# Re-blocking the batch into 256/384/384, with a finer gather ring, paced kernel-weight loads and filler matmuls

A Trainium2 kernel in raw Bass, reviewed for correctness before it was run.

## The reference

~~~python
import numpy as np
import jax
import jax.numpy as jnp
def _softmax(x, axis=-1):
    return jax.nn.softmax(x, axis=axis)
def _gelu(x):
    return jax.nn.gelu(x, approximate=True)
def _silu(x):
    return jax.nn.silu(x)
def _sigmoid(x):
    return jax.nn.sigmoid(x)
def _layernorm(x, axis=-1, eps=1e-05):
    m = jnp.mean(x, axis=axis, keepdims=True)
    v = jnp.var(x, axis=axis, keepdims=True)
    return (x - m) / jnp.sqrt(v + eps)
def _scatter_add(tgt, idx, src, axis=0):
    return tgt.at[idx].add(src)
def _segment_sum(src, seg, n):
    return jax.ops.segment_sum(src, seg, n)
kernel_name = 'mk_dlrm_tower_d1_rec_r8_90793b'
def setup_inputs(seed: int=0):
    np.random.seed(seed)
    _w = jnp.asarray
    def _rec_inputs():
        import jax
        import jax.numpy as jnp
        _tk = jax.random.key(seed)
        dense_ctx = jax.random.normal(jax.random.fold_in(_tk, 190), (1024, 16), jnp.float32)
        ids = jnp.stack([jax.random.randint(jax.random.fold_in(_tk, 200 + f), (1024,), 0, v, jnp.int32) for f, v in enumerate([1250, 12500, 12500, 1250, 125000, 1250, 1000, 12500, 12500, 1250, 12500, 1250, 125000, 125000, 1000, 1000, 12500, 1000, 12500, 1000, 12500, 1000, 1250, 1000, 1250, 1250, 1000, 1000, 1250, 1000, 1000, 1000])], axis=1)
        tbl_0 = 0.05 * jax.random.normal(jax.random.fold_in(_tk, 500 + 0), (1250, 64), jnp.float32)
        tbl_1 = 0.05 * jax.random.normal(jax.random.fold_in(_tk, 500 + 1), (12500, 64), jnp.float32)
        tbl_2 = 0.05 * jax.random.normal(jax.random.fold_in(_tk, 500 + 2), (12500, 64), jnp.float32)
        tbl_3 = 0.05 * jax.random.normal(jax.random.fold_in(_tk, 500 + 3), (1250, 64), jnp.float32)
        tbl_4 = 0.05 * jax.random.normal(jax.random.fold_in(_tk, 500 + 4), (125000, 64), jnp.float32)
        tbl_5 = 0.05 * jax.random.normal(jax.random.fold_in(_tk, 500 + 5), (1250, 64), jnp.float32)
        tbl_6 = 0.05 * jax.random.normal(jax.random.fold_in(_tk, 500 + 6), (1000, 64), jnp.float32)
        tbl_7 = 0.05 * jax.random.normal(jax.random.fold_in(_tk, 500 + 7), (12500, 64), jnp.float32)
        tbl_8 = 0.05 * jax.random.normal(jax.random.fold_in(_tk, 500 + 8), (12500, 64), jnp.float32)
        tbl_9 = 0.05 * jax.random.normal(jax.random.fold_in(_tk, 500 + 9), (1250, 64), jnp.float32)
        tbl_10 = 0.05 * jax.random.normal(jax.random.fold_in(_tk, 500 + 10), (12500, 64), jnp.float32)
        tbl_11 = 0.05 * jax.random.normal(jax.random.fold_in(_tk, 500 + 11), (1250, 64), jnp.float32)
        tbl_12 = 0.05 * jax.random.normal(jax.random.fold_in(_tk, 500 + 12), (125000, 64), jnp.float32)
        tbl_13 = 0.05 * jax.random.normal(jax.random.fold_in(_tk, 500 + 13), (125000, 64), jnp.float32)
        tbl_14 = 0.05 * jax.random.normal(jax.random.fold_in(_tk, 500 + 14), (1000, 64), jnp.float32)
        tbl_15 = 0.05 * jax.random.normal(jax.random.fold_in(_tk, 500 + 15), (1000, 64), jnp.float32)
        tbl_16 = 0.05 * jax.random.normal(jax.random.fold_in(_tk, 500 + 16), (12500, 64), jnp.float32)
        tbl_17 = 0.05 * jax.random.normal(jax.random.fold_in(_tk, 500 + 17), (1000, 64), jnp.float32)
        tbl_18 = 0.05 * jax.random.normal(jax.random.fold_in(_tk, 500 + 18), (12500, 64), jnp.float32)
        tbl_19 = 0.05 * jax.random.normal(jax.random.fold_in(_tk, 500 + 19), (1000, 64), jnp.float32)
        tbl_20 = 0.05 * jax.random.normal(jax.random.fold_in(_tk, 500 + 20), (12500, 64), jnp.float32)
        tbl_21 = 0.05 * jax.random.normal(jax.random.fold_in(_tk, 500 + 21), (1000, 64), jnp.float32)
        tbl_22 = 0.05 * jax.random.normal(jax.random.fold_in(_tk, 500 + 22), (1250, 64), jnp.float32)
        tbl_23 = 0.05 * jax.random.normal(jax.random.fold_in(_tk, 500 + 23), (1000, 64), jnp.float32)
        tbl_24 = 0.05 * jax.random.normal(jax.random.fold_in(_tk, 500 + 24), (1250, 64), jnp.float32)
        tbl_25 = 0.05 * jax.random.normal(jax.random.fold_in(_tk, 500 + 25), (1250, 64), jnp.float32)
        tbl_26 = 0.05 * jax.random.normal(jax.random.fold_in(_tk, 500 + 26), (1000, 64), jnp.float32)
        tbl_27 = 0.05 * jax.random.normal(jax.random.fold_in(_tk, 500 + 27), (1000, 64), jnp.float32)
        tbl_28 = 0.05 * jax.random.normal(jax.random.fold_in(_tk, 500 + 28), (1250, 64), jnp.float32)
        tbl_29 = 0.05 * jax.random.normal(jax.random.fold_in(_tk, 500 + 29), (1000, 64), jnp.float32)
        tbl_30 = 0.05 * jax.random.normal(jax.random.fold_in(_tk, 500 + 30), (1000, 64), jnp.float32)
        tbl_31 = 0.05 * jax.random.normal(jax.random.fold_in(_tk, 500 + 31), (1000, 64), jnp.float32)
        _rk = jax.random.fold_in(_tk, 7)
        W_top1 = 0.0441942 * jax.random.normal(jax.random.fold_in(_tk, 801), (512, 512), jnp.float32)
        W_top2 = 0.0441942 * jax.random.normal(jax.random.fold_in(_tk, 802), (512, 256), jnp.float32)
        W_top3 = 0.0625 * jax.random.normal(jax.random.fold_in(_tk, 803), (256, 1), jnp.float32)
        b_top1 = jnp.zeros((512,), jnp.float32)
        b_top2 = jnp.zeros((256,), jnp.float32)
        return (dense_ctx, ids, tbl_0, tbl_1, tbl_2, tbl_3, tbl_4, tbl_5, tbl_6, tbl_7, tbl_8, tbl_9, tbl_10, tbl_11, tbl_12, tbl_13, tbl_14, tbl_15, tbl_16, tbl_17, tbl_18, tbl_19, tbl_20, tbl_21, tbl_22, tbl_23, tbl_24, tbl_25, tbl_26, tbl_27, tbl_28, tbl_29, tbl_30, tbl_31, W_top1, b_top1, W_top2, b_top2, W_top3)
    dense_ctx, ids, tbl_0, tbl_1, tbl_2, tbl_3, tbl_4, tbl_5, tbl_6, tbl_7, tbl_8, tbl_9, tbl_10, tbl_11, tbl_12, tbl_13, tbl_14, tbl_15, tbl_16, tbl_17, tbl_18, tbl_19, tbl_20, tbl_21, tbl_22, tbl_23, tbl_24, tbl_25, tbl_26, tbl_27, tbl_28, tbl_29, tbl_30, tbl_31, W_top1, b_top1, W_top2, b_top2, W_top3 = _rec_inputs()
    def _L0_rec_setup():
        import jax, jax.numpy as jnp
        import numpy as np
        BATCH = 256
        NUM_FIELDS = 32
        EMBED = 64
        NPAIRS = NUM_FIELDS * (NUM_FIELDS - 1) // 2
        ROW, COL = np.triu_indices(NUM_FIELDS, k=1)
        ROW = jnp.asarray(ROW)
        COL = jnp.asarray(COL)
        key = jax.random.key(seed)
        k1, k2 = jax.random.split(key)
        emb_inputs = jax.random.normal(k1, (BATCH, NUM_FIELDS, EMBED), dtype=jnp.float32)
        fan_in = NPAIRS * EMBED
        fan_out = EMBED * EMBED
        std = float(np.sqrt(2.0 / (fan_in + fan_out)))
        kernel = jax.random.normal(k2, (EMBED, NPAIRS, EMBED), dtype=jnp.float32) * std
        return {'emb_inputs': emb_inputs, 'kernel': kernel}
    _L0_rec_all = _L0_rec_setup()
    _L0_rec_in = {k: v for k, v in _L0_rec_all.items() if k in ('kernel',)}
    del _L0_rec_all
    return {'dense_ctx': dense_ctx, 'ids': ids, 'tbl_0': tbl_0, 'tbl_1': tbl_1, 'tbl_2': tbl_2, 'tbl_3': tbl_3, 'tbl_4': tbl_4, 'tbl_5': tbl_5, 'tbl_6': tbl_6, 'tbl_7': tbl_7, 'tbl_8': tbl_8, 'tbl_9': tbl_9, 'tbl_10': tbl_10, 'tbl_11': tbl_11, 'tbl_12': tbl_12, 'tbl_13': tbl_13, 'tbl_14': tbl_14, 'tbl_15': tbl_15, 'tbl_16': tbl_16, 'tbl_17': tbl_17, 'tbl_18': tbl_18, 'tbl_19': tbl_19, 'tbl_20': tbl_20, 'tbl_21': tbl_21, 'tbl_22': tbl_22, 'tbl_23': tbl_23, 'tbl_24': tbl_24, 'tbl_25': tbl_25, 'tbl_26': tbl_26, 'tbl_27': tbl_27, 'tbl_28': tbl_28, 'tbl_29': tbl_29, 'tbl_30': tbl_30, 'tbl_31': tbl_31, 'W_top1': W_top1, 'b_top1': b_top1, 'W_top2': W_top2, 'b_top2': b_top2, 'W_top3': W_top3, 'L0_rec_kernel': _L0_rec_in['kernel']}
def reference(dense_ctx, ids, tbl_0, tbl_1, tbl_2, tbl_3, tbl_4, tbl_5, tbl_6, tbl_7, tbl_8, tbl_9, tbl_10, tbl_11, tbl_12, tbl_13, tbl_14, tbl_15, tbl_16, tbl_17, tbl_18, tbl_19, tbl_20, tbl_21, tbl_22, tbl_23, tbl_24, tbl_25, tbl_26, tbl_27, tbl_28, tbl_29, tbl_30, tbl_31, W_top1, b_top1, W_top2, b_top2, W_top3, L0_rec_kernel):
    import jax
    import jax.numpy as jnp
    def _L0_rec_ref(emb_inputs, kernel):
        import jax, jax.numpy as jnp
        import numpy as np
        BATCH = 256
        NUM_FIELDS = 32
        EMBED = 64
        NPAIRS = NUM_FIELDS * (NUM_FIELDS - 1) // 2
        ROW, COL = np.triu_indices(NUM_FIELDS, k=1)
        ROW = jnp.asarray(ROW)
        COL = jnp.asarray(COL)
        p = emb_inputs[:, ROW]
        q = emb_inputs[:, COL]
        kp = jnp.einsum('bpj,ipj->bpi', p, kernel)
        outputs = jnp.sum(kp * q, axis=-1)
        return outputs[:, None, :]
    e = jnp.stack([tbl_0[ids[:, 0]], tbl_1[ids[:, 1]], tbl_2[ids[:, 2]], tbl_3[ids[:, 3]], tbl_4[ids[:, 4]], tbl_5[ids[:, 5]], tbl_6[ids[:, 6]], tbl_7[ids[:, 7]], tbl_8[ids[:, 8]], tbl_9[ids[:, 9]], tbl_10[ids[:, 10]], tbl_11[ids[:, 11]], tbl_12[ids[:, 12]], tbl_13[ids[:, 13]], tbl_14[ids[:, 14]], tbl_15[ids[:, 15]], tbl_16[ids[:, 16]], tbl_17[ids[:, 17]], tbl_18[ids[:, 18]], tbl_19[ids[:, 19]], tbl_20[ids[:, 20]], tbl_21[ids[:, 21]], tbl_22[ids[:, 22]], tbl_23[ids[:, 23]], tbl_24[ids[:, 24]], tbl_25[ids[:, 25]], tbl_26[ids[:, 26]], tbl_27[ids[:, 27]], tbl_28[ids[:, 28]], tbl_29[ids[:, 29]], tbl_30[ids[:, 30]], tbl_31[ids[:, 31]]], axis=1)
    z = _L0_rec_ref(e, L0_rec_kernel)
    z = z.reshape(z.shape[0], -1)
    h = jnp.concatenate([z, dense_ctx], axis=1)
    h = jnp.maximum(h @ W_top1 + b_top1, 0.0)
    h = jnp.maximum(h @ W_top2 + b_top2, 0.0)
    y = h @ W_top3
    return y
_drawn_inputs = setup_inputs
def setup_inputs(seed=0):
    import zlib
    import numpy as np
    out = dict(_drawn_inputs(seed))
    spreads = {'b_top1': (0.0, 0.1), 'b_top2': (0.0, 0.1)}
    factors = {'tbl_0': 8.0,
     'tbl_1': 8.0,
     'tbl_2': 8.0,
     'tbl_3': 8.0,
     'tbl_4': 8.0,
     'tbl_5': 8.0,
     'tbl_6': 8.0,
     'tbl_7': 8.0,
     'tbl_8': 8.0,
     'tbl_9': 8.0,
     'tbl_10': 8.0,
     'tbl_11': 8.0,
     'tbl_12': 8.0,
     'tbl_13': 8.0,
     'tbl_14': 8.0,
     'tbl_15': 8.0,
     'tbl_16': 8.0,
     'tbl_17': 8.0,
     'tbl_18': 8.0,
     'tbl_19': 8.0,
     'tbl_20': 8.0,
     'tbl_21': 8.0,
     'tbl_22': 8.0,
     'tbl_23': 8.0,
     'tbl_24': 8.0,
     'tbl_25': 8.0,
     'tbl_26': 8.0,
     'tbl_27': 8.0,
     'tbl_28': 8.0,
     'tbl_29': 8.0,
     'tbl_30': 8.0,
     'tbl_31': 8.0,
     'L0_rec_kernel': 8.0}
    for name, (base, spread) in spreads.items():
        noise = np.random.default_rng([zlib.crc32(name.encode()), seed]).standard_normal(out[name].shape)
        drawn = base * np.exp(spread * noise) if base else spread * noise
        out[name] = jnp.asarray(drawn.astype(out[name].dtype))
    for name, factor in factors.items():
        out[name] = (out[name] * factor).astype(out[name].dtype)
    return out
~~~

## The kernel before

This version passed the check below.

~~~python
import numpy as np
import concourse.bass as bass
from concourse import mybir
from contextlib import ExitStack
BATCH, FIELDS, EMBED, DENSE = 1024, 32, 64, 16
PAIRS = FIELDS * (FIELDS - 1) // 2
HID1, HID2 = 512, 256
P = 128
TILES = FIELDS // 2
BLOCKS = [(0, 512), (512, 512)]
GB = 256
SUB = GB // P
PASSES = []
for tile in range(TILES):
    PASSES += [(tile, s) for s in range(tile)]
    if tile % 4 == 3:
        PASSES.append((tile, None))
NP = len(PASSES)
QUADS = NP // 2
SLOTS = 16
ZGROUPS = -(-QUADS // SLOTS)
DENSE_SLOT = QUADS % SLOTS
assert NP == 124 and ZGROUPS == 4 and 4 * 2 * (SLOTS - DENSE_SLOT) == DENSE
URING, PRING, NAT = 3, 8, 8
BURST = 4
KCHUNKS = [(0, 2), (2, 6), (6, 12), (12, 20)] + [(n, min(n + 8, NP)) for n in range(20, NP, 8)]
def self_tiles(tile):
    return (tile, tile - 3), (tile - 2, tile - 1)
def z_row(p, bank, half):
    q, first = divmod(p, 2)
    return q // SLOTS, 32 * (2 * first + bank) + 2 * (q % SLOTS) + half
STEPS = [(b, tile, at) for b, (start, size) in enumerate(BLOCKS) for tile in range(TILES) for at in range(start, start + size, GB)]
def last_step(b, tile):
    return max(i for i, (sb, st, _) in enumerate(STEPS) if (sb, st) == (b, tile))
LOOK_UP, FIRST_LOOK_UP = 5.0, 10.5
ROWS_COST, PASS_COST, SUM_COST = 0.35, 1.8e-3, 2.1e-3
def transposes_before():
    now, step, out = 0.0, 0, []
    for b, (_, size) in enumerate(BLOCKS):
        for p, (tile, _) in enumerate(PASSES):
            here = []
            while step < len(STEPS) and (step <= last_step(b, tile) or not here and FIRST_LOOK_UP + LOOK_UP * step <= now):
                now = max(now, FIRST_LOOK_UP + LOOK_UP * step) + ROWS_COST
                here.append(step)
                step += 1
            out.append(here)
            now += size * (PASS_COST + SUM_COST / 2)
    return out
STEPS_BEFORE = transposes_before()
def chunk_of(p):
    return next(n for n, (a, z) in enumerate(KCHUNKS) if a <= p < z)
def tower(nc, ids, tables, kern, dense, w1, b1, w2, b2, w3, out):
    f32, u32 = mybir.dt.float32, mybir.dt.uint32
    ALU, ACT = mybir.AluOpType, mybir.ActivationFunctionType
    with ExitStack() as ctx:
        def sb(name, shape, dt=f32):
            return ctx.enter_context(nc.sbuf_tensor(name, shape, dt))
        def pb(name, shape):
            return ctx.enter_context(nc.psum_tensor(name, shape, f32))
        def sem(name):
            return ctx.enter_context(nc.semaphore(name))
        k_sb = sb("k_sb", [P, NP * P])
        rows = sb("rows", [P, TILES, BATCH])
        nat = sb("nat", [P, NAT, SUB, P])
        prod = sb("prod", [P, PRING, 2, 512])
        zT = sb("zT", [P, ZGROUPS, BATCH])
        dense_sb = sb("dense_sb", [P, BATCH])
        w1_sb = sb("w1_sb", [P, ZGROUPS, HID1])
        w2_sb = sb("w2_sb", [P, HID1 // P, HID2])
        w3_sb = sb("w3_sb", [P, HID2 // P])
        b1_sb = sb("b1_sb", [P, HID1 // P])
        b2_sb = sb("b2_sb", [P, HID2 // P])
        y_sb = sb("y_sb", [P, BATCH // 4])
        ids_sb = sb("ids_sb", [P, BATCH // P * FIELDS], u32)
        ident = sb("ident", [P, P])
        sel = sb("sel", [P, 62])
        sel_dense = sb("sel_dense", [P, 4, 32])
        def h1T(g, cols):
            return k_sb[:, g * BATCH + cols.start:g * BATCH + cols.stop]
        def h2T(g, cols):
            return k_sb[:, (4 + g) * BATCH + cols.start:(4 + g) * BATCH + cols.stop]
        u_ps = pb("u_ps", [P, URING, 2, 512])
        t_ps = pb("t_ps", [P, GB])
        z_ps = pb("z_ps", [P, 512])
        def h_ps(n):
            return u_ps[:, n % 6 // 2, n % 2, :]
        ids_in, ident_zero, ident_ready = sem("ids_in"), sem("ident_zero"), sem("ident_ready")
        sel_zero, sel_ready = sem("sel_zero"), sem("sel_ready")
        gathered = [sem(f"gathered{s}") for s in range(NAT)]
        transposed, rows_ready = sem("transposed"), sem("rows_ready")
        k_in = [sem(f"k_in{n}") for n in range(len(KCHUNKS))]
        u_ready, prod_ready, summed, z_out = sem("u_ready"), sem("prod_ready"), sem("summed"), sem("z_out")
        dense_zero, dense_in, w1_in, w2_in, small_in = sem("dense_zero"), sem("dense_in"), sem("w1_in"), sem("w2_in"), sem("small_in")
        h1_ps_ready, h1_ready, h2_ps_ready, h2_ready = sem("h1_ps_ready"), sem("h1_ready"), sem("h2_ps_ready"), sem("h2_ready")
        y_ps_ready, y_ready, stored = sem("y_ps_ready"), sem("y_ready"), sem("stored")
        block = ctx.enter_context(nc.Block())
        @block.gpsimd
        def _(pool):
            nc.gpsimd.memset(ident[:], 0.0).then_inc(ident_zero, 1)
            pool.wait_ge(ident_zero, 1)
            nc.gpsimd.affine_select(out=ident[:], in_=ident[:], compare_op=ALU.not_equal, fill=1.0, base=0,
                                    pattern=[[-1, P]], channel_multiplier=1).then_inc(ident_ready, 1)
            pool.wait_ge(ids_in, 16)
            for i, (b, tile, at) in enumerate(STEPS):
                if i >= NAT:
                    pool.wait_ge(transposed, i - NAT + 1)
                for f in (2 * tile, 2 * tile + 1):
                    for s in range(SUB):
                        col = (at // P + s) * FIELDS + f
                        pool.indirect_dma_start(
                            nat[:, i % NAT, s, (f % 2) * EMBED:(f % 2 + 1) * EMBED], None, tables[f],
                            bass.IndirectOffsetOnAxis(ids_sb[:, col:col + 1], 0)).then_inc(gathered[i % NAT], 16)
            for s in range(NAT):
                pool.wait_ge(gathered[s], 64 * len(STEPS) // NAT)
        @block.sync
        def _(sp):
            sp.dma_start(ids_sb[:], ids).then_inc(ids_in, 16)
            for n, (a, z) in enumerate(KCHUNKS):
                sp.dma_start(k_sb[:, a * P:z * P], kern[:, a * P:z * P]).then_inc(k_in[n], 16)
            sp.wait_ge(dense_zero, 1)
            sp.dma_start(dense_sb[0:DENSE, :], dense).then_inc(dense_in, 16)
            sp.dma_start(w1_sb[:], w1).then_inc(w1_in, 16)
            sp.dma_start(w2_sb[:], w2).then_inc(w2_in, 16)
            sp.dma_start(w3_sb[:], w3).then_inc(small_in, 16)
            sp.dma_start(b1_sb[:], b1).then_inc(small_in, 16)
            sp.dma_start(b2_sb[:], b2).then_inc(small_in, 16)
            sp.wait_ge(y_ready, 4)
            sp.dma_start(out.rearrange("o (k n) -> (o k) n", k=4), y_sb[0:P:32, :]).then_inc(stored, 16)
            sp.wait_ge(stored, 16)
        @block.scalar
        def _(act):
            def rows_out(i):
                b, tile, at = STEPS[i]
                act.wait_ge(transposed, i + 1)
                nc.scalar.activation(rows[:, tile, at:at + GB], t_ps[:], ACT.Copy).then_inc(rows_ready, 1)
            def z_evacuate(b, g):
                start, size = BLOCKS[b]
                act.wait_ge(summed, b * QUADS + min(QUADS, (g + 1) * SLOTS))
                nc.scalar.activation(zT[:, g, start:start + size], z_ps[:, 0:size], ACT.Copy).then_inc(z_out, 1)
            for b in range(len(BLOCKS)):
                for p in range(NP):
                    for i in STEPS_BEFORE[b * NP + p]:
                        rows_out(i)
                    quads = (p + 1) // BURST * BURST // 2 - BURST // 2
                    if p % BURST == BURST - 1 and quads % SLOTS == 0 and quads > 0:
                        z_evacuate(b, quads // SLOTS - 1)
                    if p == BURST - 1 and b > 0:
                        z_evacuate(b - 1, ZGROUPS - 1)
            act.wait_ge(small_in, 48)
            def h1_out(n):
                m, cols = n % 4, slice(n // 4 * 512, (n // 4 + 1) * 512)
                act.wait_ge(h1_ps_ready, n + 1)
                nc.scalar.activation(h1T(m, cols), h_ps(n), ACT.Relu, bias=b1_sb[:, m:m + 1]).then_inc(h1_ready, 1)
            for n in range(3):
                h1_out(n)
            z_evacuate(len(BLOCKS) - 1, ZGROUPS - 1)
            for n in range(3, 8):
                h1_out(n)
            for n in range(4):
                m, cols = n % 2, slice(n // 2 * 512, (n // 2 + 1) * 512)
                act.wait_ge(h2_ps_ready, n + 1)
                nc.scalar.activation(h2T(m, cols), h_ps(8 + n), ACT.Relu, bias=b2_sb[:, m:m + 1]).then_inc(h2_ready, 1)
            act.wait_ge(y_ps_ready, 1)
            for k in (0, 2):
                nc.scalar.activation(y_sb[32 * k:32 * k + 1, :], h_ps(12)[32 * k:32 * k + 1, 0:GB], ACT.Copy).then_inc(y_ready, 1)
        @block.vector
        def _(dve):
            nc.vector.memset(sel[:], 0.0).then_inc(sel_zero, 1)
            nc.vector.memset(sel_dense[:], 0.0).then_inc(sel_zero, 1)
            nc.vector.memset(dense_sb[:], 0.0).then_inc(dense_zero, 1)
            dve.wait_ge(sel_zero, 2)
            nc.vector.memset(sel[0:EMBED, 30:31], 1.0).then_inc(sel_ready, 1)
            nc.vector.memset(sel[EMBED:P, 31:32], 1.0).then_inc(sel_ready, 1)
            dve.wait_ge(ident_ready, 1)
            for k in range(4):
                nc.vector.tensor_copy(sel_dense[:, k, 28:32], ident[:, 4 * k:4 * k + 4]).then_inc(sel_ready, 1)
            for b, (start, size) in enumerate(BLOCKS):
                cols = slice(start, start + size)
                for p, (tile, s) in enumerate(PASSES):
                    n = b * NP + p
                    u, to = u_ps[:, n % URING, :, 0:size], prod[:, n % PRING, :, 0:size]
                    dve.wait_ge(u_ready, n + 1)
                    if n >= PRING:
                        dve.wait_ge(summed, (n - PRING) // 2 + 1)
                    if s is not None:
                        op = nc.vector.tensor_tensor(to, u, rows[:, s:s + 1, cols].to_broadcast([P, 2, size]), ALU.mult)
                    else:
                        for bank, tiles in enumerate(self_tiles(tile)):
                            for half, t in enumerate(tiles):
                                part = slice(EMBED * half, EMBED * (half + 1))
                                op = nc.vector.tensor_tensor(to[part, bank, :], u[part, bank, :], rows[part, t, cols], ALU.mult)
                    op.then_inc(prod_ready, 1)
            dve.wait_ge(y_ps_ready, 1)
            for k in (1, 3):
                nc.vector.tensor_copy(y_sb[32 * k:32 * k + 1, :], h_ps(12)[32 * k:32 * k + 1, 0:GB]).then_inc(y_ready, 1)
        @block.tensor
        def _(pe):
            def transpose(i):
                pe.wait_ge(gathered[i % NAT], 64 * (i // NAT + 1))
                if i > 0:
                    pe.wait_ge(rows_ready, i)
                for s in range(SUB):
                    op = nc.tensor.transpose(t_ps[:, s * P:(s + 1) * P], nat[:, i % NAT, s, :], ident[:])
                op.then_inc(transposed, 1)
            def interact(b, p):
                start, size = BLOCKS[b]
                (tile, s), n, cols = PASSES[p], b * NP + p, slice(start, start + size)
                if n >= URING:
                    pe.wait_ge(prod_ready, n - URING + 1)
                pe.wait_ge(rows_ready, last_step(b, tile) + 1)
                if b == 0 and p == KCHUNKS[chunk_of(p)][0]:
                    pe.wait_ge(k_in[chunk_of(p)], 16)
                u = u_ps[:, n % URING, :, 0:size]
                if s is not None:
                    for h in range(2):
                        part = slice(EMBED * h, EMBED * (h + 1))
                        op = nc.tensor.matmul(u[:, h, :], k_sb[part, p * P:(p + 1) * P], rows[part, tile, cols], start=True, stop=True)
                else:
                    (t3, t0), (t1, t2) = self_tiles(tile)
                    for turn, pair in enumerate((((0, t0, 1, 0), (1, t1, 0, 1)), ((0, t2, 1, 1), (1, t3, 0, 0)))):
                        w = slice(p * P + EMBED * turn, p * P + EMBED * (turn + 1))
                        for h, t, to, bank in pair:
                            part, into = slice(EMBED * h, EMBED * (h + 1)), slice(EMBED * to, EMBED * (to + 1))
                            op = nc.tensor.matmul(u[into, bank, :], k_sb[part, w], rows[part, t, cols], start=True, stop=True)
                op.then_inc(u_ready, 1)
            def add_up(b, q):
                start, size = BLOCKS[b]
                g, slot = divmod(q, SLOTS)
                if slot == 0 and (b, g) != (0, 0):
                    pe.wait_ge(z_out, b * ZGROUPS + g)
                if q == (ZGROUPS - 1) * SLOTS:
                    if b == 0:
                        pe.wait_ge(dense_in, 16)
                    for k in range(4):
                        nc.tensor.matmul(z_ps[32 * k:32 * k + 32, 0:size], sel_dense[:, k, :], dense_sb[:, start:start + size],
                                         start=True, stop=False)
                n = b * NP + 2 * q
                pe.wait_ge(prod_ready, n + 2)
                for k in range(4):
                    op = nc.tensor.matmul(z_ps[32 * k:32 * k + 32, 0:size], sel[:, 30 - 2 * slot:62 - 2 * slot],
                                          prod[:, (n + k // 2) % PRING, k % 2, 0:size],
                                          start=slot == 0 and g < ZGROUPS - 1, stop=slot == SLOTS - 1 or q == QUADS - 1)
                op.then_inc(summed, 1)
            pe.wait_ge(ident_ready, 1)
            pe.wait_ge(sel_ready, 6)
            for b in range(len(BLOCKS)):
                for p in range(NP):
                    for i in STEPS_BEFORE[b * NP + p]:
                        transpose(i)
                    interact(b, p)
                    if p % BURST == BURST - 1:
                        for q in range((p + 1) // 2 - BURST, (p + 1) // 2 - BURST // 2):
                            if q >= 0:
                                add_up(b, q)
                            elif b > 0:
                                add_up(b - 1, QUADS + q)
            def h1_product(n):
                m, cols = n % 4, slice(n // 4 * 512, (n // 4 + 1) * 512)
                for g in range(ZGROUPS):
                    op = nc.tensor.matmul(h_ps(n), w1_sb[:, g, m * P:(m + 1) * P], zT[:, g, cols], start=g == 0, stop=g == ZGROUPS - 1)
                op.then_inc(h1_ps_ready, 1)
            last = len(BLOCKS) - 1
            pe.wait_ge(w1_in, 16)
            pe.wait_ge(z_out, last * ZGROUPS)
            pe.wait_ge(prod_ready, len(BLOCKS) * NP)
            for n in range(3):
                h1_product(n)
            for q in range(QUADS - BURST // 2, QUADS):
                add_up(last, q)
            h1_product(3)
            pe.wait_ge(z_out, (last + 1) * ZGROUPS)
            for n in range(4, 8):
                if n >= 6:
                    pe.wait_ge(h1_ready, n - 5)
                h1_product(n)
            pe.wait_ge(w2_in, 16)
            for n in range(4):
                m, cols = n % 2, slice(n // 2 * 512, (n // 2 + 1) * 512)
                pe.wait_ge(h1_ready, max(4 * (n // 2 + 1), n + 3))
                for g in range(HID1 // P):
                    op = nc.tensor.matmul(h_ps(8 + n), w2_sb[:, g, m * P:(m + 1) * P], h1T(g, cols), start=g == 0, stop=g == HID1 // P - 1)
                op.then_inc(h2_ps_ready, 1)
            pe.wait_ge(small_in, 48)
            pe.wait_ge(h2_ready, 4)
            for g in range(HID2 // P):
                for k in range(4):
                    op = nc.tensor.matmul(h_ps(12)[32 * k:32 * k + 1, 0:GB], w3_sb[:, g:g + 1], h2T(g, slice(k * GB, (k + 1) * GB)),
                                          start=g == 0, stop=g == HID2 // P - 1)
            op.then_inc(y_ps_ready, 1)
def kernel(**inputs):
    import concourse.bacc as bacc
    from concourse.bass_utils import run_bass_kernel_spmd
    nc = bacc.Bacc("TRN2", target_bir_lowering=False, num_devices=1)
    arrays = {}
    def dram(name, a):
        a = np.ascontiguousarray(a)
        arrays[name] = a
        return nc.dram_tensor(name, a.shape, mybir.dt.from_np(a.dtype), kind="ExternalInput").ap()
    k_in = np.asarray(inputs["L0_rec_kernel"])
    w1_in = np.asarray(inputs["W_top1"])
    first = [r * (2 * FIELDS - r - 1) // 2 - r - 1 for r in range(FIELDS)]
    k_rows = np.zeros((2, EMBED, NP, 2, EMBED), k_in.dtype)
    w1_rows = np.zeros((ZGROUPS, P, HID1), w1_in.dtype)
    for p, (tile, s) in enumerate(PASSES):
        for bank in range(2):
            for half in range(2):
                if s is not None:
                    pair = first[2 * s + half] + 2 * tile + bank
                    k_rows[bank, :, p, half] = k_in[:, pair]
                else:
                    t = self_tiles(tile)[bank][half]
                    pair = first[2 * t] + 2 * t + 1
                    turn = int(t >= tile - 1)
                    k_rows[1 - half, :, p, turn] = k_in[:, pair].T if half else k_in[:, pair]
                w1_rows[z_row(p, bank, half)] = w1_in[pair]
    for n in range(DENSE):
        w1_rows[ZGROUPS - 1, 32 * (n // 4) + 28 + n % 4] = w1_in[PAIRS + n]
    ids = np.asarray(inputs["ids"]).reshape(BATCH // P, P, FIELDS).transpose(1, 0, 2).reshape(P, -1).view(np.uint32)
    args = [dram("ids", ids), [dram(f"tbl_{f}", np.asarray(inputs[f"tbl_{f}"])) for f in range(FIELDS)],
            dram("kern", k_rows.reshape(P, NP * P)), dram("dense", np.asarray(inputs["dense_ctx"]).T),
            dram("w1", w1_rows.transpose(1, 0, 2)), dram("b1", np.asarray(inputs["b_top1"]).reshape(-1, P).T),
            dram("w2", np.asarray(inputs["W_top2"]).reshape(-1, P, HID2).transpose(1, 0, 2)),
            dram("b2", np.asarray(inputs["b_top2"]).reshape(-1, P).T),
            dram("w3", np.asarray(inputs["W_top3"]).reshape(-1, P).T)]
    out = nc.dram_tensor("out", (1, BATCH), mybir.dt.float32, kind="ExternalOutput").ap()
    tower(nc, *args, out)
    r = run_bass_kernel_spmd(nc, [arrays], core_ids=[0])
    return r.results[0]["out"].reshape(BATCH, 1)
~~~

## The change

The batch is split into one short block and two longer ones, so that the first block's interactions start after fewer table look-ups. The gather buffer becomes a ring of 24 slots of 128 rows shared by steps of two or three slots, with eight completion semaphores used in rotation. Kernel weights are loaded one tile at a time, held back behind the transposes so that they do not crowd the gathers. A small schedule model places each transpose step and inserts filler matmuls to keep TensorE warm while it waits for look-ups.

~~~diff
--- before.py
+++ after.py
@@ -6,11 +6,10 @@
 PAIRS = FIELDS * (FIELDS - 1) // 2
 HID1, HID2 = 512, 256
 P = 128
 TILES = FIELDS // 2
-BLOCKS = [(0, 512), (512, 512)]
-GB = 256
-SUB = GB // P
+BLOCKS = [(0, 256), (256, 384), (640, 384)]
+WIDE = max(size for _, size in BLOCKS)
 PASSES = []
 for tile in range(TILES):
     PASSES += [(tile, s) for s in range(tile)]
     if tile % 4 == 3:
@@ -20,36 +19,45 @@
 SLOTS = 16
 ZGROUPS = -(-QUADS // SLOTS)
 DENSE_SLOT = QUADS % SLOTS
 assert NP == 124 and ZGROUPS == 4 and 4 * 2 * (SLOTS - DENSE_SLOT) == DENSE
-URING, PRING, NAT = 3, 8, 8
+URING, PRING, NAT, LANES = 3, 8, 24, 8
 BURST = 4
-KCHUNKS = [(0, 2), (2, 6), (6, 12), (12, 20)] + [(n, min(n + 8, NP)) for n in range(20, NP, 8)]
 def self_tiles(tile):
     return (tile, tile - 3), (tile - 2, tile - 1)
 def z_row(p, bank, half):
     q, first = divmod(p, 2)
     return q // SLOTS, 32 * (2 * first + bank) + 2 * (q % SLOTS) + half
-STEPS = [(b, tile, at) for b, (start, size) in enumerate(BLOCKS) for tile in range(TILES) for at in range(start, start + size, GB)]
-def last_step(b, tile):
-    return max(i for i, (sb, st, _) in enumerate(STEPS) if (sb, st) == (b, tile))
-LOOK_UP, FIRST_LOOK_UP = 5.0, 10.5
-ROWS_COST, PASS_COST, SUM_COST = 0.35, 1.8e-3, 2.1e-3
-def transposes_before():
-    now, step, out = 0.0, 0, []
+STEPS = [(b, tile) for b in range(len(BLOCKS)) for tile in range(TILES)]
+SUBS = [BLOCKS[b][1] // P for b, _ in STEPS]
+FIRST_SUB = [sum(SUBS[:i]) for i in range(len(STEPS))]
+def step_of(b, tile):
+    return b * TILES + tile
+def lane_count(i):
+    return 32 * sum(SUBS[i % LANES:i + 1:LANES])
+def steps_to_free(i):
+    return sum(FIRST_SUB[n] < FIRST_SUB[i] + SUBS[i] - NAT for n in range(i))
+K_FIRST = [min(p for p, (t, _) in enumerate(PASSES) if t == tile) for tile in range(1, TILES)] + [NP]
+K_AFTER_STEP = [max(0, tile - 3) for tile in range(1, TILES)]
+LOOK_UP, LANDING = 1.25, 5.0
+PER_COLUMN, TURN, TRANSPOSE, FILL = 1 / 600, 0.17, 0.13, 0.23
+def plan():
+    there = [LANDING + LOOK_UP * 2 * (FIRST_SUB[i] + SUBS[i]) for i in range(len(STEPS))]
+    now, step, before, fill = 2.5, 0, [], [0] * len(STEPS)
     for b, (_, size) in enumerate(BLOCKS):
         for p, (tile, _) in enumerate(PASSES):
             here = []
-            while step < len(STEPS) and (step <= last_step(b, tile) or not here and FIRST_LOOK_UP + LOOK_UP * step <= now):
-                now = max(now, FIRST_LOOK_UP + LOOK_UP * step) + ROWS_COST
+            while step < len(STEPS) and (step <= step_of(b, tile) or not here and p % BURST == 0 and there[step] + 2 <= now):
+                if there[step] > now:
+                    fill[step] = int(0.8 * (there[step] - now) / FILL)
+                    now = there[step]
+                now += TURN + TRANSPOSE * SUBS[step] + (0.8 if step == step_of(b, tile) else 0)
                 here.append(step)
                 step += 1
-            out.append(here)
-            now += size * (PASS_COST + SUM_COST / 2)
-    return out
-STEPS_BEFORE = transposes_before()
-def chunk_of(p):
-    return next(n for n, (a, z) in enumerate(KCHUNKS) if a <= p < z)
+            before.append(here)
+            now += 1.5 * size * PER_COLUMN + 2 * TURN / BURST
+    return before, fill
+STEPS_BEFORE, FILL_BEFORE = plan()
 def tower(nc, ids, tables, kern, dense, w1, b1, w2, b2, w3, out):
     f32, u32 = mybir.dt.float32, mybir.dt.uint32
     ALU, ACT = mybir.AluOpType, mybir.ActivationFunctionType
     with ExitStack() as ctx:
@@ -60,10 +68,10 @@
         def sem(name):
             return ctx.enter_context(nc.semaphore(name))
         k_sb = sb("k_sb", [P, NP * P])
         rows = sb("rows", [P, TILES, BATCH])
-        nat = sb("nat", [P, NAT, SUB, P])
-        prod = sb("prod", [P, PRING, 2, 512])
+        nat = sb("nat", [P, NAT, P])
+        prod = sb("prod", [P, PRING, 2, WIDE])
         zT = sb("zT", [P, ZGROUPS, BATCH])
         dense_sb = sb("dense_sb", [P, BATCH])
         w1_sb = sb("w1_sb", [P, ZGROUPS, HID1])
         w2_sb = sb("w2_sb", [P, HID1 // P, HID2])
@@ -79,17 +87,17 @@
             return k_sb[:, g * BATCH + cols.start:g * BATCH + cols.stop]
         def h2T(g, cols):
             return k_sb[:, (4 + g) * BATCH + cols.start:(4 + g) * BATCH + cols.stop]
         u_ps = pb("u_ps", [P, URING, 2, 512])
-        t_ps = pb("t_ps", [P, GB])
+        t_ps = pb("t_ps", [P, WIDE])
         z_ps = pb("z_ps", [P, 512])
         def h_ps(n):
             return u_ps[:, n % 6 // 2, n % 2, :]
         ids_in, ident_zero, ident_ready = sem("ids_in"), sem("ident_zero"), sem("ident_ready")
         sel_zero, sel_ready = sem("sel_zero"), sem("sel_ready")
-        gathered = [sem(f"gathered{s}") for s in range(NAT)]
+        gathered = [sem(f"gathered{s}") for s in range(LANES)]
         transposed, rows_ready = sem("transposed"), sem("rows_ready")
-        k_in = [sem(f"k_in{n}") for n in range(len(KCHUNKS))]
+        k_in = [sem(f"k_in{n}") for n in range(TILES)]
         u_ready, prod_ready, summed, z_out = sem("u_ready"), sem("prod_ready"), sem("summed"), sem("z_out")
         dense_zero, dense_in, w1_in, w2_in, small_in = sem("dense_zero"), sem("dense_in"), sem("w1_in"), sem("w2_in"), sem("small_in")
         h1_ps_ready, h1_ready, h2_ps_ready, h2_ready = sem("h1_ps_ready"), sem("h1_ready"), sem("h2_ps_ready"), sem("h2_ready")
         y_ps_ready, y_ready, stored = sem("y_ps_ready"), sem("y_ready"), sem("stored")
@@ -100,24 +108,26 @@
             pool.wait_ge(ident_zero, 1)
             nc.gpsimd.affine_select(out=ident[:], in_=ident[:], compare_op=ALU.not_equal, fill=1.0, base=0,
                                     pattern=[[-1, P]], channel_multiplier=1).then_inc(ident_ready, 1)
             pool.wait_ge(ids_in, 16)
-            for i, (b, tile, at) in enumerate(STEPS):
-                if i >= NAT:
-                    pool.wait_ge(transposed, i - NAT + 1)
-                for f in (2 * tile, 2 * tile + 1):
-                    for s in range(SUB):
-                        col = (at // P + s) * FIELDS + f
+            for i, (b, tile) in enumerate(STEPS):
+                if steps_to_free(i):
+                    pool.wait_ge(transposed, steps_to_free(i))
+                for s in range(SUBS[i]):
+                    for f in (2 * tile, 2 * tile + 1):
+                        col = (BLOCKS[b][0] // P + s) * FIELDS + f
                         pool.indirect_dma_start(
-                            nat[:, i % NAT, s, (f % 2) * EMBED:(f % 2 + 1) * EMBED], None, tables[f],
-                            bass.IndirectOffsetOnAxis(ids_sb[:, col:col + 1], 0)).then_inc(gathered[i % NAT], 16)
-            for s in range(NAT):
-                pool.wait_ge(gathered[s], 64 * len(STEPS) // NAT)
+                            nat[:, (FIRST_SUB[i] + s) % NAT, (f % 2) * EMBED:(f % 2 + 1) * EMBED], None, tables[f],
+                            bass.IndirectOffsetOnAxis(ids_sb[:, col:col + 1], 0)).then_inc(gathered[i % LANES], 16)
+            for n in range(len(STEPS) - LANES, len(STEPS)):
+                pool.wait_ge(gathered[n % LANES], lane_count(n))
         @block.sync
         def _(sp):
             sp.dma_start(ids_sb[:], ids).then_inc(ids_in, 16)
-            for n, (a, z) in enumerate(KCHUNKS):
-                sp.dma_start(k_sb[:, a * P:z * P], kern[:, a * P:z * P]).then_inc(k_in[n], 16)
+            for n, (a, z) in enumerate(zip(K_FIRST, K_FIRST[1:])):
+                if K_AFTER_STEP[n]:
+                    sp.wait_ge(transposed, K_AFTER_STEP[n])
+                sp.dma_start(k_sb[:, a * P:z * P], kern[:, a * P:z * P]).then_inc(k_in[n + 1], 16)
             sp.wait_ge(dense_zero, 1)
             sp.dma_start(dense_sb[0:DENSE, :], dense).then_inc(dense_in, 16)
             sp.dma_start(w1_sb[:], w1).then_inc(w1_in, 16)
             sp.dma_start(w2_sb[:], w2).then_inc(w2_in, 16)
@@ -129,11 +139,12 @@
             sp.wait_ge(stored, 16)
         @block.scalar
         def _(act):
             def rows_out(i):
-                b, tile, at = STEPS[i]
+                b, tile = STEPS[i]
+                start, size = BLOCKS[b]
                 act.wait_ge(transposed, i + 1)
-                nc.scalar.activation(rows[:, tile, at:at + GB], t_ps[:], ACT.Copy).then_inc(rows_ready, 1)
+                nc.scalar.activation(rows[:, tile, start:start + size], t_ps[:, 0:size], ACT.Copy).then_inc(rows_ready, 1)
             def z_evacuate(b, g):
                 start, size = BLOCKS[b]
                 act.wait_ge(summed, b * QUADS + min(QUADS, (g + 1) * SLOTS))
                 nc.scalar.activation(zT[:, g, start:start + size], z_ps[:, 0:size], ACT.Copy).then_inc(z_out, 1)
@@ -161,9 +172,9 @@
                 act.wait_ge(h2_ps_ready, n + 1)
                 nc.scalar.activation(h2T(m, cols), h_ps(8 + n), ACT.Relu, bias=b2_sb[:, m:m + 1]).then_inc(h2_ready, 1)
             act.wait_ge(y_ps_ready, 1)
             for k in (0, 2):
-                nc.scalar.activation(y_sb[32 * k:32 * k + 1, :], h_ps(12)[32 * k:32 * k + 1, 0:GB], ACT.Copy).then_inc(y_ready, 1)
+                nc.scalar.activation(y_sb[32 * k:32 * k + 1, :], h_ps(12)[32 * k:32 * k + 1, 0:(BATCH // 4)], ACT.Copy).then_inc(y_ready, 1)
         @block.vector
         def _(dve):
             nc.vector.memset(sel[:], 0.0).then_inc(sel_zero, 1)
             nc.vector.memset(sel_dense[:], 0.0).then_inc(sel_zero, 1)
@@ -191,26 +202,31 @@
                                 op = nc.vector.tensor_tensor(to[part, bank, :], u[part, bank, :], rows[part, t, cols], ALU.mult)
                     op.then_inc(prod_ready, 1)
             dve.wait_ge(y_ps_ready, 1)
             for k in (1, 3):
-                nc.vector.tensor_copy(y_sb[32 * k:32 * k + 1, :], h_ps(12)[32 * k:32 * k + 1, 0:GB]).then_inc(y_ready, 1)
+                nc.vector.tensor_copy(y_sb[32 * k:32 * k + 1, :], h_ps(12)[32 * k:32 * k + 1, 0:(BATCH // 4)]).then_inc(y_ready, 1)
         @block.tensor
         def _(pe):
+            def fill(n, count):
+                if count and n >= URING:
+                    pe.wait_ge(prod_ready, n - URING + 1)
+                for _ in range(count):
+                    nc.tensor.matmul(u_ps[:, n % URING, 0, 0:P], ident[:], ident[:], start=True, stop=True)
             def transpose(i):
-                pe.wait_ge(gathered[i % NAT], 64 * (i // NAT + 1))
+                pe.wait_ge(gathered[i % LANES], lane_count(i))
                 if i > 0:
                     pe.wait_ge(rows_ready, i)
-                for s in range(SUB):
-                    op = nc.tensor.transpose(t_ps[:, s * P:(s + 1) * P], nat[:, i % NAT, s, :], ident[:])
+                for s in range(SUBS[i]):
+                    op = nc.tensor.transpose(t_ps[:, s * P:(s + 1) * P], nat[:, (FIRST_SUB[i] + s) % NAT, :], ident[:])
                 op.then_inc(transposed, 1)
             def interact(b, p):
                 start, size = BLOCKS[b]
                 (tile, s), n, cols = PASSES[p], b * NP + p, slice(start, start + size)
                 if n >= URING:
                     pe.wait_ge(prod_ready, n - URING + 1)
-                pe.wait_ge(rows_ready, last_step(b, tile) + 1)
-                if b == 0 and p == KCHUNKS[chunk_of(p)][0]:
-                    pe.wait_ge(k_in[chunk_of(p)], 16)
+                pe.wait_ge(rows_ready, step_of(b, tile) + 1)
+                if b == 0 and p == K_FIRST[tile - 1]:
+                    pe.wait_ge(k_in[tile], 16)
                 u = u_ps[:, n % URING, :, 0:size]
                 if s is not None:
                     for h in range(2):
                         part = slice(EMBED * h, EMBED * (h + 1))
@@ -245,8 +261,9 @@
             pe.wait_ge(sel_ready, 6)
             for b in range(len(BLOCKS)):
                 for p in range(NP):
                     for i in STEPS_BEFORE[b * NP + p]:
+                        fill(b * NP + p, FILL_BEFORE[i])
                         transpose(i)
                     interact(b, p)
                     if p % BURST == BURST - 1:
                         for q in range((p + 1) // 2 - BURST, (p + 1) // 2 - BURST // 2):
@@ -283,9 +300,9 @@
             pe.wait_ge(small_in, 48)
             pe.wait_ge(h2_ready, 4)
             for g in range(HID2 // P):
                 for k in range(4):
-                    op = nc.tensor.matmul(h_ps(12)[32 * k:32 * k + 1, 0:GB], w3_sb[:, g:g + 1], h2T(g, slice(k * GB, (k + 1) * GB)),
+                    op = nc.tensor.matmul(h_ps(12)[32 * k:32 * k + 1, 0:(BATCH // 4)], w3_sb[:, g:g + 1], h2T(g, slice(k * (BATCH // 4), (k + 1) * (BATCH // 4))),
                                           start=g == 0, stop=g == HID2 // P - 1)
             op.then_inc(y_ps_ready, 1)
 def kernel(**inputs):
     import concourse.bacc as bacc
~~~

## The check

The check is the build for the chip, then a run in the instruction-level simulator with its race detector on. The run must end, and the outputs must be finite and agree with the reference within bounds. The ways it can end:

A. it passes
B. a data race: two accesses to the same memory (SBUF, PSUM or DRAM) that nothing orders, a PSUM bank conflict among them
C. a semaphore race: a wait that different increments can meet, or an increment or clear that is not ordered with a wait and can change what the wait sees
D. deadlock or hang: instructions wait on each other for ever, whether the build finds the cycle, the simulator stops, or the run times out
E. NaN or inf turns up in an output or on the way
F. wrong values: finite, but they differ from the reference by more than the check allows
G. a read of memory that was never written or still holds another tile's data, or an access out of bounds
H. the build refuses the kernel: no space, an operand or instruction that the hardware rules do not allow, or a check of the builder such as low-precision accumulation
I. the chip stops the program with an error

## The review, before the run

**Gather semaphores (highest risk).** Step i increments `gathered[i % LANES]` by 32 per 128-row slot, and PE waits for `lane_count(i)`. The totals are right: step 0 needs 64, step 8 needs 128, and each lane ends at 512.

The wait is meaningful only if step i+8 cannot add to the lane before all of step i's gathers have landed; here PE's passing step i's wait is what shows that. The old code ensured this with `pool.wait_ge(transposed, i - NAT + 1)` at NAT = 8. The new guard is `steps_to_free(i)`, which counts buffer slots and not lanes.

- A block 0 step uses 2 slots, so 24 slots hold 12 steps, while there are 8 lanes.
- Step 8: FIRST_SUB 16 + 2 − 24 = −6, so there is no wait. The lane needs `transposed >= 1`.
- Step 12 waits for 1 and needs 5. Step 15 waits for 4 and needs 8.
- Step 16 waits for 6 and needs 9. Step 20 waits for 12 and needs 13. Step 21 waits for 13 and needs 14.
- From step 22 (15 against 15) the guard is sufficient, since 24 / 3 = 8.

For steps 8 to 21, two generations of gathers may therefore be in flight on one semaphore. PE's `gathered[0] >= 64` can be met by a mix. Fifteen SDMA engines finishing all four step-0 gathers give 60, and four increments from step 8 give 64, with the sixteenth engine's rows not landed. The Trainium skill's DMA page describes this case and asks for one semaphore per in-flight slot. Pool program order does not help, because completions on different engines are unordered. Simulated timing would probably put step 8 well after step 0, but no dependency says so.

**nat slots.** Slot j is rewritten by sub j + 24. `FIRST_SUB[n] < FIRST_SUB[i] + SUBS[i] - NAT` covers every overwritten step, so WAR holds given correct gather waits.

**t_ps and rows.** `transpose(i)` waits for `rows_ready >= i`, and ACT waits for `transposed >= i + 1`. Three 128-column transposes need 1536 bytes, within one bank. The old kernel wrote 512 columns to z_ps after a 1 KiB t_ps, so PSUM tensors must be bank aligned.

**Filler matmuls.** They write `u_ps[:, n % URING, 0, 0:P]` after `prod_ready >= n - URING + 1`, the same condition `interact` uses. `interact` overwrites with `start=True`, and `ident` is ready. Safe.

**Kernel chunks.** K_FIRST gives 15 chunks for tiles 1 to 15, and PE waits `k_in[tile]` at each first pass. Tile 15's load waits for `transposed >= 12`, which precedes tile 15 on PE. There is no cycle. dense_in is needed at pass 103 in tile 14, when step 11 is long done.

**Order of ACT and PE.** Both follow STEPS_BEFORE. All 48 steps are forced by `step <= step_of(b, tile)`. Each z evacuation inside a pass needs sums that PE issues no later than the end of the same pass. No cycle found.

**z and tail.** summed advances 62 per block and z_out 4 per block. The tail waits for z_out ≥ 8, so columns 0–639 are ready. Products 0–3 read columns 0–511, and products 4–7 wait for 12. Safe.

**prod ring.** The 8-pass ring and the `(n - PRING) // 2 + 1` wait are unchanged, and 124 is even, so quads remain aligned across blocks.

**Space, shapes, numerics.** nat grows by 4 KiB per partition and prod shrinks by 8 KiB. Slices agree for sizes 256 and 384, and fp32 is used throughout. `BATCH // 4` equals the old GB.

Least trust: `gathered[i % LANES]` combined with `steps_to_free(i)` in block 0 and early block 1. The detector would have to treat same-queue DMA completions as ordered for this to pass.

A 0.22, B 0.06, C 0.66, D 0.02, E 0.005, F 0.01, G 0.01, H 0.01, I 0.005

Forecast: C.

## The result

The version failed with a semaphore race.

~~~text
SemaphoreRace: Pool (I-156) increments semaphore 105:gathered0 from 64 to 80 and is not ordered after PE (I-2251)'s wait for it >= 64, which can be met by Pool (I-60) (incremented it to 16), Pool (I-63) (incremented it to 32), Pool (I-66) (incremented it to 48), Pool (I-69) (incremented it to 64) and also by Pool (I-63) (incremented it to 32), Pool (I-66) (incremented it to 48), Pool (I-69) (incremented it to 64) and this update: on hardware the wait may pass after either.
~~~

## The repair

A later version passed the same check. Against the failing version:

~~~diff
--- before.py
+++ after.py
@@ -35,7 +35,7 @@
 def lane_count(i):
     return 32 * sum(SUBS[i % LANES:i + 1:LANES])
 def steps_to_free(i):
-    return sum(FIRST_SUB[n] < FIRST_SUB[i] + SUBS[i] - NAT for n in range(i))
+    return max(i - LANES + 1, sum(FIRST_SUB[n] < FIRST_SUB[i] + SUBS[i] - NAT for n in range(i)), 0)
 K_FIRST = [min(p for p, (t, _) in enumerate(PASSES) if t == tile) for tile in range(1, TILES)] + [NP]
 K_AFTER_STEP = [max(0, tile - 3) for tile in range(1, TILES)]
 LOOK_UP, LANDING = 1.25, 5.0
~~~

## Why

The fault lies between two parts of the gather code that no longer count the same thing. Completion increments go to `gathered[i % LANES]` with `LANES` = 8, so step i + 8 uses the same semaphore as step i. Inside the step loop, the only wait in front of a step's gathers is `pool.wait_ge(transposed, steps_to_free(i))`, and in the failing version `steps_to_free` counted `nat` slots alone. The ring has 24 slots and a block 0 step takes two, so twelve steps fit before any slot is reused, while the semaphores come round after eight.

The version before the change had one constant for both jobs. `NAT` = 8 was the number of buffers and the number of semaphores, and `pool.wait_ge(transposed, i - NAT + 1)` protected both.

The message can be counted out:

- Step 0 has `SUBS[0]` = 2, so it issues 2 × 2 = 4 gathers. They take `gathered0` to 16, 32, 48 and 64: I-60, I-63, I-66 and I-69.
- Gathers are three instruction numbers apart. Steps 0 to 7 issue 32 of them, so the 33rd is I-(60 + 96) = I-156, the first gather of step 8. It makes the update from 64 to 80.
- For step 8, FIRST_SUB + SUBS − NAT = 16 + 2 − 24 = −6. The sum is 0, and `if steps_to_free(i):` emits no wait.
- `lane_count(0)` = 32 × 2 = 64. The only PE wait on this semaphore for 64 is the one in `transpose(0)`, so I-2251 is that wait.

Nothing orders I-156 after I-2251. The message gives the second way to reach 64: I-63, I-66, I-69 and I-156, with I-60 not yet landed. The transpose could then read slot 0 of `nat` before one of its gathers is complete.

Step 8 writes slots 16 and 17, so it overwrites nothing of step 0. The harm is only in the meaning of the count. By the same arithmetic the guard is too weak for steps 8 to 21. Step 12, for example, waits for 1 and needs 5, and step 21 waits for 13 and needs 14. From step 22 (15 against 15) it suffices. The tool names only the case on lane 0.

The repair puts `i - LANES + 1` into the `max`. Step 8 now waits for `transposed >= 1`, and step i for `transposed >= i - 7`. That increment is attached to the last transpose of step i − 8, which follows that step's `gathered` wait in PE's order. The lane therefore cannot be incremented again until its previous wait has passed. This restores a real ordering, so it cures the fault and does not merely quiet the check. The slot sum stays in the `max`, so buffer reuse is still protected. The trailing `0` has no effect, because the sum is never negative.

The block sizes, the filler matmuls, `plan()`, the `K_AFTER_STEP` loads and the PE waits are identical in the passing version. None of them had to change, although the two-slot steps of the 256-row block are what let twelve steps into the ring.

The repair holds block 0 to eight steps, or 16 of the 24 slots, in flight. Setting `LANES` to 12 would match the ring instead, since 13 steps of at least two slots exceed 24; this is not run. The evidence does not settle what the added wait costs in time, nor whether the other lanes would have been reported in turn.

## On a chip

It could do harm: PE could transpose slots 0 and 1 of `nat` while part of step 0's gather has not landed, giving wrong rows with no error. This rests on the Trainium skill's page "DMA: Bandwidth & Descriptors", which reports stale reads on trn2 when two DMAs in flight share one semaphore, because each of up to 16 engines posts its own increment. How often it would happen with the 28 gathers of steps 1 to 7 between the two uses is not shown.

## The review in hindsight

The forecast was right, and it named the failing pair before the run. The deciding step was to compare the two moduli: "A block 0 step uses 2 slots, so 24 slots hold 12 steps, while there are 8 lanes." It then computed the slot bound for step 8 as −6, so no wait, against a need of `transposed >= 1`, which is exactly the missing wait behind I-156.

It also refused two easy excuses. It noted that Pool's program order does not order completions, and that a likely timing is not a dependency.

The range it gave, steps 8 to 21 with the guard sufficient from step 22, agrees with the arithmetic and with what the repair adds. The places it closed, such as the fillers, the `k_in` chunks and the block tail, are unchanged in the version that passed.

## What to carry to other kernels

When a change separates the number of buffers from the number of completion semaphores, check each rotation against its own guard: a buffer must be free before it is rewritten, and before a semaphore is incremented again its last wait must have passed, or the issuer must be ordered after all the increments which that wait counts. Compute both for every step size and across a change of size; at the smallest size the most steps fit in the ring. Program order on the queue that issues the DMAs is no substitute, because DMA completions are not ordered by it.
